# A change to a kernel

A Trainium2 kernel in raw Bass. Each change is traced through the code before it is run; then its result is given, and at the end why.

## The inputs

The reference program's inputs, by name, type and shape:

~~~text
x: float32 [100000, 32]
src: int32 [50000]
dst: int32 [50000]
edge_attr_16: float32 [50000, 16]
edge_weight: float32 [50000]
L1_gnn_w: float32 [4, 32, 32]
L1_gnn_fc_w: float32 [1, 64]
L1_gnn_fc_b: float32 [1]
L1_gnn_bias: float32 [32]
L2_gnn_W1: float32 [80, 56]
L2_gnn_b1: float32 [56]
L2_gnn_W2: float32 [56, 32]
L2_gnn_b2: float32 [32]
~~~

## The kernel

This version passes the check below. Parts that the changes do not touch are left out, as marked.

~~~python
from contextlib import ExitStack
import numpy as np
import concourse.bass as bass
from concourse import mybir
ALU = mybir.AluOpType
ACT = mybir.ActivationFunctionType
AX = mybir.AxisListType
F32 = mybir.dt.float32
F16 = mybir.dt.float16
I32 = mybir.dt.int32
P = 128
N = 100000
E = 50000
F = 32
H = 4
A = 16
MID = 56
C = 14
T = 392
CHUNKS = T // C
TURNS = CHUNKS // 2
EP = P * T
ROWS = 784
NP = P * ROWS
NC = ROWS // CHUNKS
# ... lines 26 to 28 left out
RW = 36
WS, WD = 3, 2 + A
M2 = 64
CAT = 2 * F + A + 1
BIG = 1.5e38
SKIP = 200000.0
assert T % (2 * C) == 0 and EP >= E and NP >= N and PADKEY >= N and (2 * C) % 4 == 0
def build_gnn(nc, x, src, dst, attr, ew, w, fc_w, fc_b, bias, W1, b1, W2, b2, out):
# ... lines 37 to 43 left out
    with ExitStack() as ctx:
        def sb(name, shape, dt=F32):
            return ctx.enter_context(nc.sbuf_tensor(name, shape, dt))
        def sem(name):
            return ctx.enter_context(nc.semaphore(name))
# ... lines 49 to 51 left out
        before = sb("before", [P, P], F16)
# ... lines 53 to 56 left out
        onesT = sb("onesT", [P, T])
# ... lines 58 to 63 left out
        X = sb("X", [P, T, F])
        SEG = sb("SEG", [P, T + 1, F])
# ... lines 66 to 74 left out
        mark, inner_row = high, key_i
        ew_sb = sb("ew_sb", [P, T])
        keyf = sb("keyf", [P, T])
        same = [sb(f"same{k}", [P, T]) for k in range(2)]
        whole = [sb(f"whole{k}", [P, T]) for k in range(2)]
# ... lines 80 to 84 left out
        dst_row = [sb(f"dst_row{k}", [P, T], I32) for k in range(2)]
        out_row = [sb(f"out_row{k}", [P, T], I32) for k in range(2)]
        a_src = sb("a_src", [P, H, T])
        a_dst = sb("a_dst", [P, H, T])
        seg_flat = SEG[:, :, :].rearrange("p t f -> p (t f)")
        back, own_score = (seg_flat[:, q * H * T:(q + 1) * H * T].rearrange("p (h t) -> p h t", h=H)
                           for q in range(2))
        fore = seg_flat[:, 2 * H * T:2 * H * T + H * (T + 1)].rearrange("p (h t) -> p h t", h=H)
        onehot = [sb(f"onehot{i}", [P, T], F16) for i in range(4)]
        half_i = sb("half_i", [P, 2], I32)
# ... lines 95 to 107 stand in the diff
        int_c = sb("int_c", [P, 2, C], I32)
# ... lines 109 to 116 stand in the diff
        std = sb("std", [P, 3 * C])
        cen = sb("cen", [P, NC, F])
        cen_flat = cen[:, :, :].rearrange("p c f -> p (c f)")
        sqr = sb("sqr", [P, NC, F])
        both = sb("both", [P, 2 * C, F])
        ha, hb = both[:, 0:C, :], both[:, C:2 * C, :]
        a_dst_flat = a_dst[:, :, :].rearrange("p h t -> p (h t)")
# ... lines 124 to 130 stand in the diff
        prod = node_in_all[:, :, :].rearrange("p b n -> p (b n)")[:, 0:C * H * F]\
            .rearrange("p (c h f) -> p c h f", h=H, f=F)
        node_out = [sb(f"node_out{b}", [P, NC, F]) for b in range(2)]
# ... lines 134 to 137 left out
        dst_prev = sb("dst_prev", [P, 1], I32)
        dst_next = sb("dst_next", [P, 1], I32)
        disorder = sb("disorder", [P, 1])
        unsorted = sb("unsorted", [1, 1], I32)
        fix = sb("fix", [P, RW])
        fix_c = sb("fix_c", [P, RW])
        fix_row = sb("fix_row", [P, 1], I32)
        fix_h = sb("fix_h", [P, 1, F])
# ... lines 146 to 151 stand in the diff
        endsT = sb("endsT", [F, 2, P])
        carryT = sb("carryT", [F, P + 1])
        carryT_back = sb("carryT_back", [F, P])
        carry = sb("carry", [P, F])
        carry_back = sb("carry_back", [P, F])
        hist_ps = ctx.enter_context(nc.psum_tensor("hist_ps", [P, 512], F32))
        count_ps = [ctx.enter_context(nc.psum_tensor(f"count_ps{b}", [P, 512], F32)) for b in range(2)]
        turn_ps = [ctx.enter_context(nc.psum_tensor(f"turn_ps{b}", [P, 512], F32)) for b in range(2)]
        y_ps = ctx.enter_context(nc.psum_tensor("y_ps", [P, 512], F32))
        hid_ps = ctx.enter_context(nc.psum_tensor("hid_ps", [P, 512], F32))
        y_banks = [y_ps, hid_ps]
        turn_banks = [turn_ps[0], turn_ps[1], count_ps[0], count_ps[1]]
        hid_banks = [hid_ps, hist_ps]
        carry_ps = ctx.enter_context(nc.psum_tensor("carry_ps", [P, 512], F32))
        turns = {e: sem(f"turns_{e}") for e in ("dve", "act", "pool", "sp", "pe")}
        dve_chain = sem("dve_chain")
# ... lines 168 to 178 left out
        disorder_ready, disorder_sum, unsorted_ready = sem("disorder_ready"), sem("disorder_sum"), sem("unsorted_ready")
        sorted_used, edges_loaded = sem("sorted_used"), sem("edges_loaded")
        q_used, q_last, fix_ready, fix_written = sem("q_used"), sem("q_last"), sem("fix_ready"), sem("fix_written")
# ... lines 182 to 187 left out
        gathers = {n: sems(f"gather_{n}_") for n in ("l0", "l1", "l2", "l3")}
        scatters = {n: sems(f"scatter_{n}_") for n in ("l0", "l1", "l2", "l3")}
# ... lines 190 to 198 left out
        turned, copied = sem("turned"), sem("copied")
        attr_loaded, attr_used = sems("attr_loaded"), sems("attr_used")
        cat_ready, cat_used, hid_ready, hid_copied = sem("cat_ready"), sem("cat_used"), sem("hid_ready"), sem("hid_copied")
        x2_ready, x2_copied = sem("x2_ready"), sem("x2_copied")
        node_loaded, node_used, node_ready, node_stored = (
            sems("node_loaded"), sems("node_used"), sems("node_ready"), sems("node_stored"))
# ... lines 205 to 209 left out
        def take(eng, s, n=1):
            eng.wait_ge(s, n)
            eng.sem_inc(s, -n)
# ... lines 213 to 215 left out
        def dst_unsorted(eng):
            eng.wait_ge(unsorted_ready, 1)
            return eng.value_load(unsorted[0:1, 0:1], min_val=0, max_val=1) != 0
        block = ctx.enter_context(nc.Block())
        GROUPS = [(0, 4), (4, 8), (8, 12), (12, 14)]
        @block.gpsimd
        def _(pool):
            nc.gpsimd.iota(digits_row[:, :], [[1, T]], base=0, channel_multiplier=0,
                           allow_small_or_imprecise_dtypes=True)
            nc.gpsimd.iota(half_i[:, :], [[0, 2]], base=0, channel_multiplier=1)
            nc.gpsimd.memset(ident[:, :], 0.0)
            nc.gpsimd.memset(before[:, :], 1.0)
            nc.gpsimd.memset(rest[:, :], 1.0)
            nc.gpsimd.memset(ones16[:, :], 1.0)
# ... lines 230 to 237 stand in the diff
                                    base=0, pattern=[[-1, P]], channel_multiplier=1).then_inc(consts_iota, 1)
            nc.gpsimd.affine_select(out=before[:, :], in_=before[:, :], compare_op=ALU.is_ge, fill=0.0,
                                    base=-1, pattern=[[1, P]], channel_multiplier=-1).then_inc(consts_iota, 1)
            nc.gpsimd.affine_select(out=rest[:, :], in_=rest[:, :], compare_op=ALU.is_ge, fill=0.0,
                                    base=0, pattern=[[-1, P]], channel_multiplier=1).then_inc(consts_iota, 1)
            nc.gpsimd.affine_select(out=first_row[:, :], in_=first_row[:, :], compare_op=ALU.is_ge, fill=0.0,
                                    base=0, pattern=[[0, P]], channel_multiplier=-1).then_inc(consts_iota, 1)
# ... lines 245 to 247 left out
            def gather(b, way, table, width, s):
                for j in range(C):
                    pool.indirect_dma_start(
                        got[b][:, (way * C + j) * width:(way * C + j + 1) * width], None, table,
                        bass.IndirectOffsetOnAxis(ap=row_c[b][:, way, j:j + 1], axis=0),
                        bounds_check=N - 1, oob_is_err=False).then_inc(s, 16)
            def scatter(b, table, data, width, s, bound):
                for j in range(C):
                    pool.indirect_dma_start(
                        table, bass.IndirectOffsetOnAxis(ap=row_c[b][:, 2, j:j + 1], axis=0),
                        data[:, j * width:(j + 1) * width], None,
                        bounds_check=bound, oob_is_err=False).then_inc(s, 16)
            def sort(k, W):
                for n in range(2):
                    with pool.Fori(0, TURNS) as i:
                        for b in range(2):
                            take(pool, rows_ready[b])
                            take(pool, pay_ready[b])
                            scatter(b, (mid_table, edge_table)[n][k],
                                    put[b][:, :], W,
                                    sort_scatter[2 * k + n][b], EP - 1)
                    for b in range(2):
                        pool.wait_ge(sort_scatter[2 * k + n][b], PRIME + 16 * C * TURNS)
                    pool.sem_inc(pass_written, 1)
# ... lines 272 to 274 left out
            for layer, (table, width, ways, target, wide) in enumerate((
# ... lines 276 to 282 left out
                def scatter_chunk(b):
                    take(pool, put_ready[b])
                    scatter(b, target, put[b][:, :], wide, scatters[name][b], N - 1)
                if layer in (0, 3):
# ... lines 287 to 289 left out
                    with pool.Fori(0, TURNS - 1) as i:
# ... lines 291 to 295 left out
                else:
                    with pool.Fori(0, TURNS) as i:
                        for b in range(2):
                            gather_chunk(b)
                    if layer == 2:
                        pool.wait_ge(nodes_done, 1)
# ... lines 302 to 313 stand in the diff
        @block.sync
        def _(sp):
            sp.dma_start(key_i[:, :], src.rearrange("(p t) -> p t", t=T)).then_inc(edges_in, 16)
            sp.dma_start(ew_sb[:, :], ew.rearrange("(p t) -> p t", t=T)).then_inc(edges_in, 16)
            sp.dma_start(dst_row[1][:, :], dst.rearrange("(p t) -> p t", t=T)).then_inc(edges_in, 16)
            sp.dma_start(src_row[1][:, :], src.rearrange("(p t) -> p t", t=T)).then_inc(edges_in, 16)
            sp.wait_ge(staging_set, 1)
            sp.dma_start(dst_prev[1:P, :], dst.rearrange("(p t) -> p t", t=T)[0:P - 1, T - 1:T],
                         allow_slow_non_contiguous=True).then_inc(edges_in, 16)
            sp.dma_start(dst_next[0:P - 1, :], dst.rearrange("(p t) -> p t", t=T)[1:P, 0:1],
# ... lines 324 to 329 left out
            for q in (0, M2):
                sp.dma_start(W1_sb[0:CAT - 1, q:q + MID], W1).then_inc(consts_load, 16)
                sp.dma_start(W1_sb[CAT - 1:CAT, q:q + MID], b1.rearrange("(a n) -> a n", a=1)).then_inc(consts_load, 16)
                sp.dma_start(W2_sb[q:q + MID, :], W2).then_inc(consts_load, 16)
            sp.dma_start(W2_sb[MID:MID + 1, :], b2.rearrange("(a n) -> a n", a=1)).then_inc(consts_load, 16)
# ... lines 335 to 340 left out
            with sp.Fori(0, TURNS) as i:
                for b in range(2):
                    c = i * 2 + b
                    take(sp, init_out[b], 32)
                    sp.dma_start(node_out[b][:, :, :], xv[:, bass.ts(c, NC), :]).then_inc(init_in[b], 16)
                    take(sp, init_padded[b])
                    sp.dma_start(x1v[:, bass.ts(c, NC), :], node_out[b][:, :, :]).then_inc(init_out[b], 16)
                    sp.dma_start(x2v[:, bass.ts(c, NC), :], node_in[b][:, :, :]).then_inc(init_out[b], 16)
# ... lines 349 to 380 left out
            with sp.Fori(0, TURNS) as i:
                for b in range(2):
                    take(sp, h1_ready[b])
                    sp.dma_start(h1v[:, i * 2 + b, :], put[b][:, 0:C * F]).then_inc(h1_stored[b], 16)
# ... lines 385 to 393 left out
            with sp.Fori(0, TURNS) as i:
                for b in range(2):
                    c = i * 2 + b
                    take(sp, attr_used[b])
                    sp.dma_start(attr_c[b][:, :, :], av[:, bass.ts(c, C), :]).then_inc(attr_loaded[b], 16)
                    take(sp, node_used[b])
                    sp.dma_start(node_in[b][:, :, :], x2v[:, bass.ts(c, NC), :]).then_inc(node_loaded[b], 16)
            sp.wait_ge(layer_done, 4)
        @block.scalar
        def _(act):
            act.wait_ge(staging_set, 2)
            act.wait_ge(consts_iota, 5)
            def sort(k, W):
                for n in range(2):
                    take(act, pay_made)
                    with act.Fori(0, TURNS) as i:
                        for b in range(2):
                            landed(act, "act", sort_scatter[2 * k + n][b], i * (16 * C) + PRIME)
                            pc = put[b][:, 0:C * W].rearrange("p (c w) -> p c w", w=W)
                            nc.scalar.activation(pc, PAY[k][:, bass.ts(i * 2 + b, C), :], ACT.Copy).then_inc(pay_ready[b], 1)
                            if k == 0 and n == 0:
                                take(act, init_in[b], 16)
                                nc.scalar.activation(node_in[b][:, :, 0:F], node_out[b][:, :, :], ACT.Copy)\
                                    .then_inc(init_padded[b], 1)
            sort(0, WS)
            with act.If(dst_unsorted(act)):
                act.wait_ge(attr_in, 16)
                act.wait_ge(sorted_used, 1)
                nc.scalar.activation(PAY[1][:, :, 2:WD], scan_in.rearrange("p (t a) -> p t a", a=A),
                                     ACT.Copy).then_inc(attr_copied, 1)
                sort(1, WD)
            def root(n, m=1):
                for _ in range(m):
                    take(act, var_ready)
                    nc.scalar.activation(std[:, 0:n], var[:, 0:n], ACT.Sqrt).then_inc(std_ready, 1)
            with act.Fori(0, TURNS) as i:
                for b in range(2):
                    root(2 * C)
                    root(C)
            root(1)
            with act.Fori(0, TURNS) as i:
                root(C, 2)
# ... lines 436 to 439 left out
            with act.Fori(0, TURNS) as i:
                for b in range(2):
                    for g, (j0, j1) in enumerate(GROUPS):
                        take(act, turned)
# ... lines 444 to 446 left out
                        nc.scalar.activation(qT[g % 2][:, 0:(j1 - j0) * P], turn_ps[g % 2][:, 0:(j1 - j0) * P],
                                             ACT.Copy).then_inc(copied, 1)
# ... lines 449 to 489 stand in the diff
            with act.Fori(0, TURNS) as i:
                root(C, 2)
        @block.tensor
        def _(pe):
            pe.wait_ge(consts_iota, 5)
            pe.wait_ge(consts_dve, 1)
            def turn_ends(ways=1):
                take(pe, ends_ready)
                nc.tensor.transpose(carry_ps[0:F, 0:P], ends[:, 0, :], ident[:, :])
                nc.tensor.transpose(carry_ps[0:F, P:2 * P], ends[:, 1, :], ident[:, :]).then_inc(ends_turned, 1)
                take(pe, carry_ready)
                for q in range(ways):
# ... lines 502 to 511 stand in the diff
                        for q in range(0, T, 8):
                            t = nc.tensor.matmul(carry_ps[:, 0:P], hot16[0][:, q:q + 8, :].rearrange("p t a -> p (t a)"),
# ... lines 514 to 519 stand in the diff
                    take(pe, base_ready)
                    if n == 0:
                        nc.tensor.matmul(hist_ps[:, 0:HIGH], ones16[:, :], high_hot[1][:, 0:HIGH], start=True,
                                         stop=True).then_inc(high_free, 2)
                    for q in range(2):
                        nc.tensor.matmul(count_ps[q][:, 0:R], first_row[:, :], base[:, 0:R], start=True, stop=True,
                                         skip_group_check=True)
                    with pe.Fori(0, TURNS) as i:
                        for j in range(2 * C):
                            pe.wait_ge(rank_hot, j + 1)
                            nc.tensor.matmul(count_ps[j % 2][:, 0:R], before[:, :], onehot[j % 4][:, 0:R],
                                             start=False, stop=True, skip_group_check=True).then_inc(rank_ready, 1)
                            pe.wait_ge(rank_read, j + 1)
                            nc.tensor.matmul(count_ps[1 - j % 2][:, 0:R], rest[:, :], onehot[(j - 1) % 4][:, 0:R],
                                             start=False, stop=True, skip_group_check=True).then_inc(rank_free, 1)
                            nc.tensor.matmul(count_ps[1 - j % 2][:, 0:R], ones16[:, :], onehot[j % 4][:, 0:R],
                                             start=False, stop=True, skip_group_check=True).then_inc(rank_done, 1)
                            if n == 0:
                                pe.wait_ge(high_hot_ready, j + 1)
                                nc.tensor.matmul(hist_ps[:, 0:HIGH], ones16[:, :], high_hot[j % 2][:, 0:HIGH],
                                                 start=False, stop=True, skip_group_check=True).then_inc(high_free, 1)
                        if n == 0:
# ... lines 542 to 550 stand in the diff
            turn_ends(2)
            turn_ends(2)
            turn_ends(2)
            pe.wait_ge(consts_load, 16 * 11)
            with pe.Fori(0, TURNS) as i:
                for b in range(2):
                    take(pe, q_ready)
                    def turn(g):
                        j0, j1 = GROUPS[g]
# ... lines 560 to 562 left out
                        t.then_inc(turned, 1)
                    turn(0)
                    take(pe, y_used)
                    for g, (j0, j1) in enumerate(GROUPS):
                        if g < 3:
                            turn(g + 1)
                        pe.wait_ge(copied, g + 1)
# ... lines 570 to 573 left out
                    pe.sem_inc(copied, -4)
            turn_ends()
            with pe.Fori(0, TURNS) as i:
                for b in range(2):
                    take(pe, cat_ready)
                    for g, (j0, j1) in enumerate(GROUPS):
# ... lines 580 to 582 left out
                        t.then_inc(turned, 1)
                    def hidden(g):
                        n = (GROUPS[g][1] - GROUPS[g][0]) * P
                        pe.wait_ge(copied, g + 1)
                        nc.tensor.matmul(hid_banks[g % 2][:, 0:n], W1_sb[:, :], catT[g % 2][:, 0:n], start=True,
                                         stop=True, skip_group_check=True).then_inc(hid_ready, 1)
                    hidden(0)
                    take(pe, y_used)
                    for g, (j0, j1) in enumerate(GROUPS):
                        if g < 3:
                            hidden(g + 1)
                        pe.wait_ge(hid_copied, g + 1)
# ... lines 595 to 598 left out
                    pe.sem_inc(copied, -4)
                    pe.sem_inc(hid_copied, -4)
# ... lines 601 to 603 left out
        def _(dve):
            v = nc.vector
            chain = [0]
            def link(ins):
                chain[0] += 1
                ins.then_inc(dve_chain, 1)
                dve.wait_ge(dve_chain, chain[0])
            def chain_end():
                if chain[0]:
                    dve.sem_inc(dve_chain, -chain[0])
                chain[0] = 0
            def per_row(a, n, f=F):
                return a.unsqueeze(2).to_broadcast([P, n, f])
            def per_feature(a, n, f=F):
                return a.unsqueeze(1).to_broadcast([P, n, f])
# ... lines 619 to 625 left out
            def scale(n):
                link(v.tensor_tensor(cen[:, 0:n, :], cen[:, 0:n, :], per_row(std[:, 0:n], n), ALU.mult))
            def layernorm_relu(src_ap, dst_ap, n):
                center(src_ap, n)
                root(n)
                scale(n)
                link(v.tensor_scalar(dst_ap, cen[:, 0:n, :], 0.0, None, ALU.max))
            def root(n):
                dve.sem_inc(var_ready, 1)
                take(dve, std_ready)
                link(v.reciprocal(std[:, 0:n], std[:, 0:n]))
            link(v.memset(dst_prev[:, :], -1))
            link(v.memset(dst_next[:, :], -1))
# ... lines 639 to 641 left out
            link(v.memset(edge_prev[0][:, :], -1.0))
            link(v.memset(edge_next[0][:, :], -1.0))
            dve.sem_inc(staging_set, 1)
            link(v.memset(onesT[:, :], 1.0))
            link(v.memset(fix[:, :], 0.0))
# ... lines 647 to 649 left out
            link(v.tensor_scalar(half_i[:, 1:2], half_i[:, 1:2], 15, None, ALU.bitwise_and))
            link(v.tensor_copy(half_f[:, :], half_i[:, :]))
            link(v.tensor_scalar(block_mask[:, :], digits_row[:, 0:8], half_f[:, 0:1], None, ALU.is_equal))
# ... lines 653 to 669 stand in the diff
                link(v.tensor_copy(ends[:, 0, 0:f], values))
                v.tensor_copy(ends[:, 1, 0:f], factors.to_broadcast([P, f])).then_inc(dve_chain, 1)
# ... lines 672 to 682 left out
                link(v.tensor_copy(endsT[:, :, :], carry_ps[0:F, 0:2 * P].rearrange("f (a p) -> f a p", a=2)))
                if op == ALU.max:
                    link(v.tensor_scalar(endsT[:, 1, :], endsT[:, 1, :], -1.0, BIG, ALU.add, ALU.mult))
# ... lines 686 to 695 left out
                if back:
                    v.tensor_copy(carry_back[:, :], carry_ps[:, 256 + F:256 + 2 * F]).then_inc(dve_chain, 1)
                    chain[0] += 1
                link(v.tensor_copy(carry[:, :], carry_ps[:, 256:256 + F]))
            def first_places(R, q_hist):
# ... lines 701 to 706 stand in the diff
                        dve.sem_inc(pay_made, 1)
                        whole_i = out_row[k]
# ... lines 709 to 714 left out
                        for q, (half, half_int) in enumerate(((junk, whole_i), (hist_sb, key_i))):
                            link(v.tensor_copy(half[:, :], half_int[:, :]))
# ... lines 717 to 729 stand in the diff
                    else:
                        take(dve, high_free, 2)
# ... lines 732 to 741 left out
                    chain_end()
                    with dve.Fori(0, TURNS) as i:
                        for b in range(2):
                            link(v.tensor_scalar(digit_c[:, :], digit[:, bass.ts(i * 2 + b, C)], 1.0, None, ALU.mult))
# ... lines 746 to 836 left out
            def passed(name, b, i, ways):
                landed(dve, "dve", gathers[name][b], (i + 1) * (16 * C * ways))
# ... lines 839 to 849 left out
            def gather_loop(name, sides, body, after=None):
                chain_end()
                with dve.Fori(0, TURNS - 1) as i:
# ... lines 853 to 858 left out
                    chain_end()
                for b in range(2):
                    passed(name, b, TURNS - 1, len(sides))
                    body(b, TURNS - 1)
                    if after:
                        after(b, TURNS - 1)
                chain_end()
            def find_fixes(k):
                link(v.tensor_tensor(mark[:, :], last[k][:, :], whole[k][:, :], ALU.mult))
                link(v.tensor_copy(junk[:, :], out_row[k][:, :]))
                link(v.tensor_tensor(hist_sb[:, :], junk[:, :], mark[:, :], ALU.mult))
                link(v.tensor_reduce(sums[:, 0:1], hist_sb[:, :], AX.X, ALU.add))
                link(v.tensor_reduce(sums[:, 1:2], mark[:, :], AX.X, ALU.add))
                link(v.tensor_scalar(sums[:, 1:2], sums[:, 1:2], -SKIP, SKIP, ALU.mult, ALU.add))
                link(v.tensor_tensor(sums[:, 0:1], sums[:, 0:1], sums[:, 1:2], ALU.add))
                link(v.tensor_copy(fix_row[:, :], sums[:, 0:1]))
# ... lines 875 to 880 stand in the diff
                link(v.tensor_copy(row_c[b][:, 2, :], inner_row[:, bass.ts(c, C)]))
# ... lines 882 to 891 stand in the diff
                c = i * 2 + b
                layernorm_relu(rows_of(b, 0, 2), both[:, :, :], 2 * C)
                link(v.tensor_tensor(X[:, bass.ts(c, C), :], rows_of(b, 1), per_row(onesT[:, 0:C], C), ALU.mult))
                link(v.tensor_tensor(ha[:, :, :], ha[:, :, :], hb[:, :, :], ALU.subtract))
                link(v.tensor_tensor(ha[:, :, :], ha[:, :, :], per_row(ew_sb[:, bass.ts(c, C)], C), ALU.mult))
                scan_chunk(c, ha, same[0][:, bass.ts(c, C)], ALU.mult, ALU.add)
            l0_sides = [(0, dst_row[0]), (1, src_row[0])]
# ... lines 899 to 901 left out
            find_fixes(0)
            dve.wait_ge(consts_load, 16 * 11)
            for h in range(H):
                dve.sem_inc(w_used, 1)
                take(dve, w_loaded, 16)
                for side in range(2):
                    link(v.tensor_tensor(w_prod, w_head, per_feature(fcw_sb[:, side * F:(side + 1) * F], F), ALU.mult))
# ... lines 909 to 924 left out
            dve.sem_inc(fix_ready, 1)
# ... lines 926 to 958 left out
            def l1_gathered(b, i):
                c = i * 2 + b
                rows = put[b][:, 0:C * F].rearrange("p (c w) -> p c w", w=F)
# ... lines 962 to 1032 left out
            with dve.Fori(0, TURNS - 1) as i:
# ... lines 1034 to 1037 left out
                chain_end()
            for b in range(2):
                take(dve, q_used)
                if b == 0:
                    weigh(1, CHUNKS - 1)
                l1_put(b, CHUNKS - 2 + b, TURNS - 1)
            take(dve, y_used)
            carries(ALU.add, SEG[:, T, :], whole[0][:, T - 1:T], F)
            link(v.tensor_tensor(fix[:, 0:F], fix[:, 0:F], carry[:, :], ALU.add))
            link(v.tensor_tensor(fix[:, 0:F], fix[:, 0:F], carry_l0[:, :], ALU.add))
            dve.sem_inc(fix_ready, 1)
            chain_end()
            neutral_column(-BIG)
            dve.wait_ge(layer_done, 2)
            l2_sides = [(0, src_row[1]), (1, dst_row[1])]
            first_rows(l2_sides)
            for b in range(2):
# ... lines 1055 to 1064 stand in the diff
                link(v.tensor_tensor(both[:, :, :], rows[:, :, 0:F], per_feature(bias_sb[:, :], 2 * C), ALU.add))
                dve.sem_inc(x2_ready, 1)
                center(both[:, :, :], 2 * C)
                link(v.tensor_scalar(var[:, 2 * C:3 * C], rows[:, 0:C, F], 1.0, None, ALU.max))
                root(3 * C)
                link(v.tensor_scalar(more[:, bass.ts(c, C)], std[:, 2 * C:3 * C], 1.0, None, ALU.mult))
                scale(2 * C)
                take(dve, cat_used)
                for side in range(2):
                    link(v.tensor_scalar(cat[:, :, side * F:(side + 1) * F], cen[:, side * C:(side + 1) * C, :],
                                         0.0, None, ALU.max))
                take(dve, attr_loaded[b], 16)
                link(v.tensor_copy(cat[:, :, 2 * F:2 * F + A], attr_c[b][:, :, :]))
                dve.sem_inc(attr_used[b], 1)
                dve.sem_inc(cat_ready, 1)
                take(dve, x2_copied)
            def l2_maxima(c):
                take(dve, y_ready)
                scan_chunk(c, y_ps[:, 0:C * F].rearrange("p (c w) -> p c w", w=F), digit[:, bass.ts(c, C)],
                           ALU.add, ALU.max)
                dve.sem_inc(y_used, 1)
            def l2_nodes(b):
                take(dve, node_loaded[b], 16)
                take(dve, node_stored[b], 32)
                link(v.tensor_tensor(node_out[b][:, :, :], node_in[b][:, :, 0:F], per_feature(bias_sb[:, :], NC), ALU.add))
                dve.sem_inc(node_used[b], 1)
                center(node_out[b][:, :, :], NC)
                root(NC)
                scale(NC)
                link(v.scalar_tensor_tensor(out=node_out[b][:, :, :], in0=cen[:, 0:NC, :], scalar=0.0,
                                            in1=node_out[b][:, :, :], op0=ALU.max, op1=ALU.add))
                dve.sem_inc(node_ready[b], 1)
            l2_nodes(0)
            passed("l2", 0, 0, 2)
            l2_edges(0, 0)
            give_rows(0, 2, l2_sides)
            chain_end()
            with dve.Fori(0, TURNS - 2) as i:
                for b in (1, 0):
                    c = i * 2 + (1 if b else 2)
                    l2_nodes(b)
                    passed("l2", b, i if b else i + 1, 2)
                    l2_edges(b, c)
# ... lines 1108 to 1114 stand in the diff
                if c + 2 < CHUNKS:
# ... lines 1116 to 1161 stand in the diff
                link(v.tensor_tensor(ha, ha, per_row(more[:, bass.ts(c, C)], C), ALU.mult))
                scan_chunk(c, ha, same[1][:, bass.ts(c, C)], ALU.mult, ALU.add)
            def l3_put(b, i):
                def rows_made(c, rows):
                    link(v.tensor_tensor(ha, SEG[:, bass.ds(c * C + 1, C), :], per_row(deg[1][:, bass.ts(c, C)], C),
                                         ALU.mult))
                    link(v.tensor_tensor(rows, ha, X[:, bass.ts(c, C), :], ALU.add))
                put_inner("l3", b, i, F, rows_made)
            gather_loop("l3", [(0, src_row[1])], l3_gathered, l3_put)
            carries(ALU.add, SEG[:, T, :], whole[1][:, T - 1:T], F)
            link(v.scalar_tensor_tensor(out=fix[:, 0:F], in0=carry[:, :], scalar=fix_std[:, 0:1], in1=fix[:, 0:F],
                                        op0=ALU.mult, op1=ALU.add))
            dve.sem_inc(fix_ready, 1)
# ... lines 1175 to 1199 left out
~~~

## The check

Each version is built for the chip and then run in the instruction-level simulator with its race detector on. The run must end, and the outputs must be finite and agree with the reference within bounds. A version can fail by a data race, a semaphore race, a deadlock, NaN or inf, wrong values, a read of memory that it has not written, or a refusal by the build. The simulator fills memory that was never written with NaN and refuses most reads of bytes that still belong to an earlier tile.

## Change 1, to the kernel above

~~~diff
--- before.py
+++ after.py
@@ -95,13 +95,13 @@
         half_f = sb("half_f", [P, 2])
         block_mask = sb("block_mask", [P, 8])
         place_mask = sb("place_mask", [P, 16])
-        pairs = sb("pairs", [P, 8, 16])
         pair_sums = sb("pair_sums", [P, 16])
         spread16 = sb("spread16", [P, 16, 16])
         high_hot = [sb(f"high_hot{i}", [P, HIGH + 1], F16) for i in range(2)]
         digit_c = sb("digit_c", [P, C])
         high_c = sb("high_c", [P, C])
         base = sb("base", [P, T])
+        pairs = base[:, 0:P].rearrange("p (k b) -> p k b", b=16)
         hist_sb = sb("hist_sb", [P, T])
         junk = sb("junk", [P, T])
         rank_c = sb("rank_c", [P, C])
@@ -109,8 +109,8 @@
         flt_c = sb("flt_c", [P, 2, C])
         row_c = [sb(f"row_c{b}", [P, 3, C], I32) for b in range(2)]
         got = [sb(f"got{b}", [P, 2 * C * RW]) for b in range(2)]
-        put_all = [sb(f"put{b}", [P, 4 * P]) for b in range(2)]
-        put = [a[:, 0:C * RW] for a in put_all]
+        put = [sb(f"put{b}", [P, C * RW]) for b in range(2)]
+        hidT = [sb(f"hidT{b}", [P, 4 * P]) for b in range(2)]
         attr_c = [sb(f"attr_c{b}", [P, C, A]) for b in range(2)]
         sums = sb("sums", [P, NC])
         var = sb("var", [P, 3 * C])
@@ -124,7 +124,6 @@
         a_src_flat = a_src[:, :, :].rearrange("p h t -> p (h t)")
         cat = a_dst_flat[:, 0:C * CAT].rearrange("p (c k) -> p c k", k=CAT)
         catT = [a_src_flat[0:CAT, q * 4 * P:(q + 1) * 4 * P] for q in range(2)]
-        hidT = [a[0:2 * M2, :] for a in put_all]
         qT = [a_src_flat[:, q * 4 * P:(q + 1) * 4 * P] for q in range(2)]
         node_in_all = sb("node_in", [P, 2, NC * RW])
         node_in = [node_in_all[:, b, :].rearrange("p (r w) -> p r w", w=RW) for b in range(2)]
@@ -146,6 +145,9 @@
         fix_score = sb("fix_score", [P, H, 1])
         fix_std = sb("fix_std", [P, 1])
         carry_l0 = sb("carry_l0", [P, F])
+        fix_x2 = sb("fix_x2", [P, F])
+        fix_max = sb("fix_max", [P, F])
+        gain_l2 = sb("gain_l2", [P, F])
         edge_prev = [sb(f"edge_prev{k}", [P, 1]) for k in range(2)]
         edge_next = [sb(f"edge_next{k}", [P, 1]) for k in range(2)]
         ends = sb("ends", [P, 2, F])
@@ -230,8 +232,9 @@
             nc.gpsimd.memset(first_row[:, :], 1.0)
             for b in range(2):
                 nc.gpsimd.memset(got[b][:, :], 0.0)
-                nc.gpsimd.memset(put_all[b][:, :], 0.0)
+                nc.gpsimd.memset(put[b][:, :], 0.0)
                 nc.gpsimd.memset(node_in[b][:, :, :], 0.0)
+                nc.gpsimd.memset(hidT[b][:, :], 1.0)
             pool.drain().then_inc(consts_iota, 1)
             pool.wait_ge(consts_iota, 1)
             nc.gpsimd.affine_select(out=ident[:, :], in_=ident[:, :], compare_op=ALU.not_equal, fill=1.0,
@@ -302,12 +305,11 @@
                     with pool.Fori(0, TURNS) as i:
                         for b in range(2):
                             scatter_chunk(b)
-                if layer != 2:
-                    take(pool, fix_ready)
-                    pool.indirect_dma_start(target, bass.IndirectOffsetOnAxis(ap=fix_row[:, 0:1], axis=0),
-                                            fix[:, 0:wide], None, bounds_check=N - 1, oob_is_err=False)\
-                        .then_inc(fix_written, 16)
-                    pool.wait_ge(fix_written, 16 * {0: 1, 1: 2, 3: 3}[layer])
+                take(pool, fix_ready)
+                pool.indirect_dma_start(target, bass.IndirectOffsetOnAxis(ap=fix_row[:, 0:1], axis=0),
+                                        fix[:, 0:wide], None, bounds_check=N - 1, oob_is_err=False)\
+                    .then_inc(fix_written, 16)
+                pool.wait_ge(fix_written, 16 * (layer + 1))
                 for b in range(2):
                     pool.wait_ge(scatters[name][b], PRIME + 16 * C * TURNS)
                 pool.sem_inc(layer_done, 1)
@@ -449,41 +451,49 @@
             x3v = x3_table.rearrange("(p r) f -> p r f", p=P)
             ov = out.rearrange("(p r) f -> p r f", p=P)
             act.sem_inc(cat_used, 1)
-            with act.Fori(0, TURNS) as i:
-                for b in range(2):
-                    c = i * 2 + b
-                    root(NC)
-                    take(act, node_ready[b])
-                    act.dma_start(x3v[:, bass.ts(c, NC), :], node_out[b][:, :, :]).then_inc(node_stored[b], 16)
-                    act.dma_start(ov[:, bass.ts(c, NC), :], node_out[b][:, :, :]).then_inc(node_stored[b], 16)
-                    take(act, x2_ready)
-                    nc.scalar.activation(X[:, bass.ts(c, C), :], hb, ACT.Copy).then_inc(x2_copied, 1)
-                    root(3 * C)
-                    def copy_cat(g):
-                        n = (GROUPS[g][1] - GROUPS[g][0]) * P
-                        pe_bank = turn_banks[g]
-                        act.wait_ge(turned, g + 1)
-                        nc.scalar.activation(catT[g % 2][:, 0:n], pe_bank[0:CAT, 0:n], ACT.Copy).then_inc(copied, 1)
-                    def copy_hid(g):
-                        n = (GROUPS[g][1] - GROUPS[g][0]) * P
-                        act.wait_ge(hid_ready, g + 1)
-                        nc.scalar.activation(hidT[g % 2][0:MID, 0:n], hid_banks[g % 2][0:MID, 0:n], ACT.Relu, scale=0.99)
-                        nc.scalar.activation(hidT[g % 2][M2:M2 + MID, 0:n], hid_banks[g % 2][M2:M2 + MID, 0:n],
-                                             ACT.Copy, scale=0.01).then_inc(hid_copied, 1)
-                    copy_cat(0)
-                    copy_cat(1)
-                    for g in range(4):
-                        copy_hid(g)
-                        if g < 2:
-                            copy_cat(g + 2)
-                        if g == 1:
-                            act.sem_inc(cat_used, 1)
-                    act.sem_inc(turned, -4)
-                    act.sem_inc(hid_ready, -4)
+            def l2_nodes(b, c):
+                root(NC)
+                take(act, node_ready[b])
+                act.dma_start(x3v[:, bass.ts(c, NC), :], node_out[b][:, :, :]).then_inc(node_stored[b], 16)
+                act.dma_start(ov[:, bass.ts(c, NC), :], node_out[b][:, :, :]).then_inc(node_stored[b], 16)
+            def copy_cat(g):
+                n = (GROUPS[g][1] - GROUPS[g][0]) * P
+                act.wait_ge(turned, g + 1)
+                nc.scalar.activation(catT[g % 2][:, 0:n], turn_banks[g][0:CAT, 0:n], ACT.Copy).then_inc(copied, 1)
+            def copy_hid(g):
+                n = (GROUPS[g][1] - GROUPS[g][0]) * P
+                act.wait_ge(hid_ready, g + 1)
+                nc.scalar.activation(hidT[g % 2][0:MID, 0:n], hid_banks[g % 2][0:MID, 0:n], ACT.Relu, scale=0.99)
+                nc.scalar.activation(hidT[g % 2][M2:M2 + MID, 0:n], hid_banks[g % 2][M2:M2 + MID, 0:n],
+                                     ACT.Copy, scale=0.01).then_inc(hid_copied, 1)
+            def l2_edges(c):
+                take(act, x2_ready)
+                nc.scalar.activation(X[:, bass.ts(c, C), :], hb, ACT.Copy).then_inc(x2_copied, 1)
+                root(3 * C)
+                copy_cat(0)
+                copy_cat(1)
+                for g in range(4):
+                    copy_hid(g)
+                    if g < 2:
+                        copy_cat(g + 2)
+                    if g == 1:
+                        act.sem_inc(cat_used, 1)
+                act.sem_inc(turned, -4)
+                act.sem_inc(hid_ready, -4)
+            with act.Fori(0, TURNS - 1) as i:
+                for b in range(2):
+                    l2_nodes(b, i * 2 + b)
+                    l2_edges(i * 2 + b)
+            l2_nodes(0, CHUNKS - 2)
+            l2_edges(CHUNKS - 2)
+            l2_nodes(1, CHUNKS - 1)
+            root(C)
             for b in range(2):
                 take(act, node_stored[b], 32)
             act.sem_inc(nodes_done, 1)
-            with act.Fori(0, TURNS) as i:
+            root(C)
+            l2_edges(CHUNKS - 1)
+            with act.Fori(1, TURNS) as i:
                 root(C, 2)
             take(act, deg_ready)
             nc.scalar.activation(deg[1][:, :], deg[1][:, :], ACT.Sqrt).then_inc(deg_rooted, 1)
@@ -502,10 +512,7 @@
                     t = nc.tensor.transpose(carry_ps[:, 256 + q * F:256 + (q + 1) * F], (carryT, carryT_back)[q][:, 0:P],
                                             ident[0:F, 0:F])
                 t.then_inc(carry_turned, 1)
-            take(pe, disorder_ready)
-            nc.tensor.matmul(carry_ps[0:1, 0:1], disorder[:, :], onesT[:, 0:1], start=True, stop=True)\
-                .then_inc(disorder_sum, 1)
-            def sort():
+            def sort(k):
                 for n, R in enumerate((LOW, HIGH)):
                     if n == 0:
                         take(pe, hot16_ready)
@@ -514,6 +521,10 @@
                                                  hot16[1][:, q:q + 8, :].rearrange("p t a -> p (t a)"),
                                                  start=(q == 0), stop=(q == T - 8))
                         t.then_inc(pairs_ready, 1)
+                        if k == 0:
+                            take(pe, disorder_ready)
+                            nc.tensor.matmul(y_ps[0:1, 0:1], disorder[:, :], onesT[:, 0:1], start=True,
+                                             stop=True).then_inc(disorder_sum, 1)
                         take(pe, spread_ready)
                         nc.tensor.matmul(hist_ps[:, 0:R], onesT[:, 0:P], spread16[:, :, :].rearrange("p a b -> p (a b)"),
                                          start=True, stop=True).then_inc(hist_ready, 1)
@@ -542,9 +553,9 @@
                             pe.sem_inc(high_hot_ready, -2 * C)
                         pe.sem_inc(rank_hot, -2 * C)
                         pe.sem_inc(rank_read, -2 * C)
-            sort()
+            sort(0)
             with pe.If(dst_unsorted(pe)):
-                sort()
+                sort(1)
             turn_ends()
             turn_ends()
             turn_ends()
@@ -653,17 +664,6 @@
             link(v.tensor_scalar(place_mask[:, :], digits_row[:, 0:16], half_f[:, 1:2], None, ALU.is_equal))
             dve.sem_inc(consts_dve, 1)
             dve.wait_ge(edges_in, 96)
-            link(v.tensor_copy(keyf[:, :], dst_row[1][:, :]))
-            link(v.tensor_copy(edge_prev[1][:, :], dst_prev[:, :]))
-            link(v.tensor_copy(edge_next[1][:, :], dst_next[:, :]))
-            link(v.tensor_tensor(junk[:, 0:1], keyf[:, 0:1], edge_prev[1][:, :], ALU.is_lt))
-            link(v.tensor_tensor(junk[:, 1:T], keyf[:, 1:T], keyf[:, 0:T - 1], ALU.is_lt))
-            link(v.tensor_reduce(disorder[:, :], junk[:, :], AX.X, ALU.add))
-            dve.sem_inc(disorder_ready, 1)
-            take(dve, disorder_sum)
-            link(v.tensor_scalar(junk[0:1, 0:1], carry_ps[0:1, 0:1], 1.0, None, ALU.min))
-            link(v.tensor_copy(unsorted[:, :], junk[0:1, 0:1]))
-            dve.sem_inc(unsorted_ready, 1)
             chain_end()
             def carries(op, values, factors, f, back=None):
                 neutral = 0.0 if op == ALU.add else -BIG
@@ -701,6 +701,19 @@
                 link(v.tensor_copy(hist_sb[:, 0:R], q_hist[:, 0:R]))
                 link(v.tensor_tensor_scan(base[:, 0:R], onesT[:, 0:R], hist_sb[:, 0:R], 0.0, ALU.mult, ALU.add))
                 link(v.tensor_tensor(base[:, 0:R], base[:, 0:R], hist_sb[:, 0:R], ALU.subtract))
+            def count_disorder():
+                link(v.tensor_copy(keyf[:, :], dst_row[1][:, :]))
+                link(v.tensor_copy(edge_prev[1][:, :], dst_prev[:, :]))
+                link(v.tensor_copy(edge_next[1][:, :], dst_next[:, :]))
+                link(v.tensor_tensor(junk[:, 0:1], keyf[:, 0:1], edge_prev[1][:, :], ALU.is_lt))
+                link(v.tensor_tensor(junk[:, 1:T], keyf[:, 1:T], keyf[:, 0:T - 1], ALU.is_lt))
+                link(v.tensor_reduce(disorder[:, :], junk[:, :], AX.X, ALU.add))
+                dve.sem_inc(disorder_ready, 1)
+            def decide_order():
+                take(dve, disorder_sum)
+                link(v.tensor_scalar(junk[0:1, 0:1], y_ps[0:1, 0:1], 1.0, None, ALU.min))
+                link(v.tensor_copy(unsorted[:, :], junk[0:1, 0:1]))
+                dve.sem_inc(unsorted_ready, 1)
             def sort(k):
                 for n, R in enumerate((LOW, HIGH)):
                     if n == 0:
@@ -717,13 +730,17 @@
                             link(v.tensor_tensor(hot16[q], per_row(half[:, :], T, 16),
                                                  per_feature(digits_row[:, 0:16], T, 16), ALU.is_equal))
                         dve.sem_inc(hot16_ready, 1)
+                        if k == 0:
+                            count_disorder()
                         take(dve, pairs_ready)
-                        link(v.tensor_tensor(pairs[:, :, :], carry_ps[:, 0:P].rearrange("p (k b) -> p k b", b=16),
+                        link(v.tensor_tensor(pairs, carry_ps[:, 0:P].rearrange("p (k b) -> p k b", b=16),
                                              per_row(block_mask[:, :], 8, 16), ALU.mult))
-                        link(v.tensor_reduce(pair_sums[:, :], pairs[:, :, :].rearrange("p k b -> p b k"), AX.X, ALU.add))
+                        link(v.tensor_reduce(pair_sums[:, :], pairs.rearrange("p k b -> p b k"), AX.X, ALU.add))
                         link(v.tensor_tensor(spread16[:, :, :], per_row(place_mask[:, :], 16, 16),
                                              per_feature(pair_sums[:, :], 16, 16), ALU.mult))
                         dve.sem_inc(spread_ready, 1)
+                        if k == 0:
+                            decide_order()
                         take(dve, hist_ready)
                         first_places(R, hist_ps)
                         link(v.memset(high_hot[1][:, :], 0.0))
@@ -875,6 +892,11 @@
                 link(v.scalar_tensor_tensor(out=junk[:, :], in0=whole[k][:, :], scalar=SKIP, in1=junk[:, :],
                                             op0=ALU.mult, op1=ALU.add))
                 link(v.tensor_copy(inner_row[:, :], junk[:, :]))
+            def keep_marked(kept, rows, c, width=F):
+                marked = cen_flat[:, 0:C * width].rearrange("p (c w) -> p c w", w=width)
+                link(v.tensor_tensor(marked, rows, per_row(mark[:, bass.ts(c, C)], C, width), ALU.mult))
+                link(v.tensor_reduce(fix_c[:, 0:width], marked.rearrange("p c w -> p w c"), AX.X, ALU.add))
+                link(v.tensor_tensor(kept[:, 0:width], kept[:, 0:width], fix_c[:, 0:width], ALU.add))
             def put_inner(name, b, i, width, rows_made):
                 c = i * 2 + b
                 landed(dve, "dve", scatters[name][b], i * (16 * C) + PRIME)
@@ -882,10 +904,7 @@
                 rows = put[b][:, 0:C * width].rearrange("p (c w) -> p c w", w=width)
                 rows_made(c, rows)
                 dve.sem_inc(put_ready[b], 1)
-                marked = cen_flat[:, 0:C * width].rearrange("p (c w) -> p c w", w=width)
-                link(v.tensor_tensor(marked, rows, per_row(mark[:, bass.ts(c, C)], C, width), ALU.mult))
-                link(v.tensor_reduce(fix_c[:, 0:width], marked.rearrange("p c w -> p w c"), AX.X, ALU.add))
-                link(v.tensor_tensor(fix[:, 0:width], fix[:, 0:width], fix_c[:, 0:width], ALU.add))
+                keep_marked(fix, rows, c, width)
             def neutral_column(value):
                 link(v.memset(SEG[:, 0, :], value))
             def l0_gathered(b, i):
@@ -1055,10 +1074,11 @@
                 dve.sem_inc(attr_used[b], 1)
                 dve.sem_inc(node_stored[b], 32)
                 dve.sem_inc(node_used[b], 1)
-                link(v.memset(put_all[b][:, :], 1.0))
             link(v.memset(cat, 1.0))
             link(v.tensor_scalar(digit[:, :], same[1][:, :], -1.0, BIG, ALU.add, ALU.mult))
-            link(v.tensor_scalar(base[:, :], whole[1][:, :], -1.0, BIG, ALU.add, ALU.mult))
+            find_fixes(1)
+            link(v.memset(fix_x2[:, :], 0.0))
+            link(v.memset(fix_max[:, :], 0.0))
             chain_end()
             def l2_edges(b, c):
                 rows = rows_of(b, 0, 2, RW)
@@ -1108,7 +1128,7 @@
                     give_rows(b, c + 2, l2_sides)
                     l2_maxima(c - 1)
                 chain_end()
-            for c in range(CHUNKS - 3, CHUNKS):
+            for c in range(CHUNKS - 3, CHUNKS - 1):
                 l2_nodes(c % 2)
                 passed("l2", c % 2, c // 2, 2)
                 l2_edges(c % 2, c)
@@ -1116,46 +1136,54 @@
                     give_rows(c % 2, c + 2, l2_sides)
                 l2_maxima(c - 1)
                 chain_end()
-            def l2_own(c):
-                columns = slice(c * C, (c + 1) * C) if isinstance(c, int) else bass.ts(c, C)
-                layernorm_relu(X[:, columns, :], hb, C)
             def l2_put(b, c, i):
                 landed(dve, "dve", scatters["l2"][b], i * (16 * C) + PRIME)
-                link(v.tensor_copy(row_c[b][:, 2, :], out_row[1][:, bass.ts(c, C)]))
+                link(v.tensor_copy(row_c[b][:, 2, :], inner_row[:, bass.ts(c, C)]))
                 rows = put[b][:, 0:C * F].rearrange("p (c w) -> p c w", w=F)
-                link(v.tensor_tensor(rows, per_row(base[:, bass.ts(c, C)], C), per_feature(carry[:, :], C), ALU.add))
-                link(v.tensor_tensor(rows, rows, SEG[:, bass.ds(c * C + 1, C), :], ALU.max))
-                link(v.scalar_tensor_tensor(out=rows, in0=rows, scalar=0.01, in1=rows, op0=ALU.mult, op1=ALU.max))
-                link(v.tensor_tensor(rows, rows, hb, ALU.max))
-                link(v.tensor_tensor(rows, rows, X[:, bass.ts(c, C), :], ALU.add))
+                x2 = X[:, bass.ts(c, C), :]
+                layernorm_relu(x2, hb, C)
+                best = SEG[:, bass.ds(c * C + 1, C), :]
+                link(v.scalar_tensor_tensor(out=ha, in0=best, scalar=0.01, in1=best, op0=ALU.mult, op1=ALU.max))
+                link(v.tensor_tensor(ha, ha, hb, ALU.max))
+                link(v.tensor_tensor(rows, ha, x2, ALU.add))
                 dve.sem_inc(put_ready[b], 1)
-                link(v.tensor_scalar(X[:, bass.ts(c, C), :], rows, 1.0, None, ALU.mult))
-            l2_own(0)
+                keep_marked(fix_x2, x2, c)
+                keep_marked(fix_max, ha, c)
+                link(v.tensor_scalar(x2, rows, 1.0, None, ALU.mult))
+            l2_nodes(1)
+            for c in range(2):
+                l2_put(c, c, 0)
+            chain_end()
+            passed("l2", 1, TURNS - 1, 2)
+            l2_edges(1, CHUNKS - 1)
+            l2_maxima(CHUNKS - 2)
+            l2_put(0, 2, 1)
             l2_maxima(CHUNKS - 1)
             take(dve, y_used)
+            l2_put(1, 3, 1)
+            chain_end()
+            with dve.Fori(2, TURNS) as i:
+                for b in range(2):
+                    l2_put(b, i * 2 + b, i)
+                chain_end()
             carries(ALU.max, SEG[:, T, :], whole[1][:, T - 1:T], F)
-            chain_end()
-            with dve.Fori(0, TURNS - 1) as i:
-                for b in range(2):
-                    c = i * 2 + b
-                    l2_put(b, c, i)
-                    l2_own(c + 1)
-                chain_end()
-            l2_put(0, CHUNKS - 2, TURNS - 1)
-            l2_own(CHUNKS - 1)
-            l2_put(1, CHUNKS - 1, TURNS - 1)
+            link(v.scalar_tensor_tensor(out=gain_l2[:, :], in0=carry[:, :], scalar=0.01, in1=carry[:, :],
+                                        op0=ALU.mult, op1=ALU.max))
+            link(v.tensor_tensor(gain_l2[:, :], gain_l2[:, :], fix_max[:, :], ALU.max))
+            link(v.tensor_tensor(fix[:, 0:F], fix_x2[:, :], gain_l2[:, :], ALU.add))
+            dve.sem_inc(fix_ready, 1)
+            link(v.tensor_tensor(gain_l2[:, :], gain_l2[:, :], fix_max[:, :], ALU.subtract))
             chain_end()
             neutral_column(0.0)
             link(v.tensor_scalar(deg[1][:, :], deg[1][:, :], 1.0, None, ALU.max))
             dve.sem_inc(deg_ready, 1)
             take(dve, deg_rooted)
             link(v.reciprocal(deg[1][:, :], deg[1][:, :]))
-            find_fixes(1)
             link(v.tensor_tensor(junk[:, :], deg[1][:, :], mark[:, :], ALU.mult))
             link(v.tensor_reduce(fix_std[:, :], junk[:, :], AX.X, ALU.add))
-            link(v.memset(fix[:, :], 0.0))
             dve.wait_ge(layer_done, 3)
             first_rows([(0, src_row[1])])
+            link(v.tensor_copy(fix[:, 0:F], gain_l2[:, :]))
             def l3_gathered(b, i):
                 c = i * 2 + b
                 layernorm_relu(rows_of(b), ha, C)
~~~

### Trace

1. Hunks in order.
 - `pairs` becomes a view of `base[:, 0:P]`.
 - `put` shrinks to `C * RW` columns; `hidT` gets tiles of its own.
 - New tiles: `fix_x2`, `fix_max`, `gain_l2`.
 - Pool memsets `put` to 0 and `hidT` to 1.
 - Layer 2 now also takes `fix_ready`, scatters `fix`, and waits `16 * (layer + 1)`.
 - ACT's layer-2 loop is split; `nodes_done` rises before the last `l2_edges`.
 - PE puts the disorder sum into `y_ps` inside `sort(0)`.
 - DVE moves the disorder count there too.
 - `keep_marked` is factored out.
 - `find_fixes(1)` moves to the start of layer 2.
 - The `l2_put` order changes, and layer 3 starts `fix` from `gain_l2`.

2. Does `pairs` overwrite a live `base`? `pairs` takes columns 0 to 127 of 392. In `sort(k)`, n = 0, it is written, then reduced into `pair_sums`, and only later does `first_places` write `base`. In `sort(1)` the last PE reader of `base` was the `first_row` matmul of the previous pass. PE issues its rank matmuls after that one, and MATMULs complete in order (the Trainium skill, "TensorE: Matmul & The Clock Gate"). DVE works through those ranks before it gets here. The old layer-2 use of `base` is removed.

3. Can the moved disorder sum deadlock or collide? DVE: inc `hot16_ready`, `count_disorder` incs `disorder_ready`, take `pairs_ready`, inc `spread_ready`, take `disorder_sum`. PE: take `hot16_ready`, pairs matmuls, inc `pairs_ready`, take `disorder_ready`, matmul into `y_ps`, inc `disorder_sum`, take `spread_ready`. No cycle. While DVE reads `carry_ps`, PE writes `y_ps`, another bank. `junk` is a digit half, but both `hot16` forms are linked before the count overwrites it. ACT and PE test `unsorted_ready` after their first sort. Whether the hidden sort lines keep something in `keyf` across this point is not shown.

4. Who gives `hidT` its ones rows? Pool memsets it to 1.0 before `pool.drain().then_inc(consts_iota, 1)`. ACT and PE both wait for 5, which is the drain plus four `affine_select` increments. `copy_hid` writes rows 0:56 and 64:120, so row 56, the `b2` row, stays 1. Nothing else writes `hidT`, and the scatters no longer share its bytes.

5. Space: `hidT` adds 4096 bytes per partition, the three fix tiles 384; `put` loses 64 and `pairs` 512. Net growth is 3904 bytes. Many tile lines are left out, so the total cannot be formed; a small risk stays.

6. Roots, with C = 14, CHUNKS = 28, TURNS = 14, NC = 28. DVE does nodes and edges 0, then i = 0..11 gives chunks 1 to 24, then `range(25, 27)` gives 25 and 26. Next come nodes 27 (NC), puts 0 and 1 (C, C), edges 27 (3C), put 2, put 3, and the loop 2..13 with 24 puts. ACT does 13 turns for chunks 0 to 25, nodes and edges 26, nodes 27, `root(C)`, `nodes_done`, `root(C)`, `l2_edges(27)`, then 13 × 2 roots of C. Puts 2 to 27 are 26. Widths and counts agree.

7. Is `nodes_done` early for the scatters? ACT takes 32 from each `node_stored[b]` after issuing both stores of chunk 27. Per b: 32 primed plus 14 × 32 from DMAs, less 14 × 32 taken by DVE, leaves exactly 32. DVE's last take precedes its `node_ready` increment, so ACT cannot steal it. All x3 and out stores have landed before a scatter.

8. Does Pool still reach the scatters? `give_rows` for chunk 27 happens at c = 25, so its gather does not need edges 27. DVE puts 0 and 1 use primed scatter counts; put 2 waits for scatter 0, which needs `nodes_done`. ACT reaches that after the root of put 0 and the node stores, neither of which needs put 2. No cycle. Put 1 writes `row_c[1][:, 2, :]` while gather 27 may read ways 0 and 1: disjoint columns.

9. `both`, `X` and y flow. Edges 27 overwrites `ha` and `hb` after put 1 has been linked; ACT copies `hb` between `x2_ready` and `x2_copied`. It writes X chunk 27 while earlier chunks are already finished. `l2_maxima(26)` incs `y_used`, PE writes y for 27, `l2_maxima(27)` incs again and DVE takes it. SEG chunks 0 to 3 are complete before their puts.

10. `find_fixes(1)` rewrites `fix_row`, `mark` and `inner_row` after `dve.wait_ge(layer_done, 2)`, and layer 1's fix DMA was awaited before that. `digit` is written just before it; the printed aliasing names only `high` and `key_i`. `last[1]` was already read after layer 2 in the old order.

11. Values. Rows with `whole` = 1 are skipped by `inner_row`; their run end goes through `fix`. Leaky ReLU is monotone, so the maximum of leaky(carry) and `fix_max` equals the old result. Then `fix = fix_x2 + gain`, and `gain_l2 - fix_max` is what X lacks at the marked edge. Layer 3 starts from that and adds the marked rows, which include X. A neutral carry is about -BIG; a tenfold-tenth of it is finite, and masked products multiply finite numbers. Unmarked partitions have rows above N - 1 and are dropped.

12. Correction to step 11's wording: the factor is 0.01, giving about -1.5e36, still finite.

13. Is `fix` overwritten under Pool's DMA? DVE writes layer 3's start only after `layer_done` 3, which follows the wait for 48. The next subtraction touches `gain_l2`, not `fix`. The layer-3 gathers also wait on that count, so they see the fixed rows.

14. Weighing: no fault follows from the printed lines. The riskiest new access is the early scatter into x3 beside the last edge chunk, closed by `take(act, node_stored[b], 32)` before `act.sem_inc(nodes_done, 1)` and by the separate `hidT`. Hidden uses of `keyf` and the space total remain as doubt. The forecast is a pass.

Verdict before the run: it passes the check (chance of passing: 80 in 100).

### Result

The version passed the check.

## Why change 1 passed

A near version failed with a data race:

~~~text
PsumBankConflict: PSUM bank conflict (core 0): DVE READ(carry_ps) and the earlier PE WRITE(carry_ps) both use PSUM bank 7, partitions 0-31, and nothing orders them: the earlier instruction is PE instruction #50 and engine DVE is only synchronized with PE instructions through #49.
Prior Instruction I-2676 :  PE Matmult out=[dt.float32@carry_ps_set+128:[[512, 1], [1, 1]]] in=[dt.float32@onesT_set:[[392, 128], [1, 1]], dt.float32@disorder_set:[[1, 128], [1, 1]]] start_tensor_calc=True stop_tensor_calc=True tile_size=(128, 32) tile_position=(0, 0)  update:S[disorder_sum]++1
[cut]
~~~

From that version to this one:

~~~diff
--- before.py
+++ after.py
@@ -524,5 +524,5 @@
                         if k == 0:
                             take(pe, disorder_ready)
-                            nc.tensor.matmul(carry_ps[0:1, P:P + 1], disorder[:, :], onesT[:, 0:1], start=True,
+                            nc.tensor.matmul(y_ps[0:1, 0:1], disorder[:, :], onesT[:, 0:1], start=True,
                                              stop=True).then_inc(disorder_sum, 1)
                         take(pe, spread_ready)
@@ -712,5 +712,5 @@
             def decide_order():
                 take(dve, disorder_sum)
-                link(v.tensor_scalar(junk[0:1, 0:1], carry_ps[0:1, P:P + 1], 1.0, None, ALU.min))
+                link(v.tensor_scalar(junk[0:1, 0:1], y_ps[0:1, 0:1], 1.0, None, ALU.min))
                 link(v.tensor_copy(unsorted[:, :], junk[0:1, 0:1]))
                 dve.sem_inc(unsorted_ready, 1)
~~~

The easiest place to break is the disorder sum, which now runs inside `sort(0)`. PE signals `pairs_ready` and then, once `disorder_ready` is up, issues the disorder matmul. DVE, after `take(dve, pairs_ready)`, reads `carry_ps[:, 0:P]` for `pairs`. DVE waits for `disorder_sum` only later, in `decide_order()`, so nothing orders that read and the disorder matmul. What keeps them apart is the output `y_ps[0:1, 0:1]`, a separate PSUM tensor with its own bank.

The near version wrote `carry_ps[0:1, P:P + 1]`. That column is outside the 128 that DVE reads, but it is in the same bank. The message gives bank 7, partitions 0-31. The loop `range(0, T, 8)` issues 49 matmuls. DVE is synchronized through #49, and the earlier write is #50, whose operands are `onesT` and `disorder`. The reader is likely the `pairs` multiplication, since the later `decide_order()` read follows `take(dve, disorder_sum)`.

The deciding rule is that different engines must be ordered per bank and 32-partition quadrant, even at disjoint columns. The message shows the checker enforcing it, and the Trainium skill, "PSUM — Partial Sum Buffer", reports the hardware error. The old kernel took `disorder_sum` before any sort began, which ordered the two.

The trace in hindsight. The forecast was right. Step 3 decided it: "While DVE reads `carry_ps`, PE writes `y_ps`, another bank" is exactly what the near version lacked. Step 14 instead ranked the early scatter beside the last edge chunk as the riskiest access; its closing lines hold as well.

Step 11 is false in "a tenfold-tenth of it": the scalar is 0.01, so the neutral carry becomes -1.5e36. Step 12 corrects this.

The space sum (3904 bytes net), the 26 remaining roots, the `node_stored` balance of 32 and the wait for 48 recount as stated.

Steps 3 and 5 left doubts on unprinted lines: uses of `keyf`, and the space total. The result settles both for the build and the simulated run.

To carry over. When a matmul is moved between another PE result's signal and DVE's read of that result, check that its output lies in a different PSUM bank, or that a wait orders the two. Disjoint columns of one bank and quadrant are not enough.
